# A change to a kernel

A Trainium2 kernel in raw Bass. Each change is traced through the code before it is run; then its result is given, and at the end why.

## The kernel

This version passes the check below. Parts that the changes do not touch are left out, as marked.

~~~python
from contextlib import ExitStack
import concourse.bass as bass
from concourse import mybir
F32 = mybir.dt.float32
F32R = mybir.dt.float32r
I32 = mybir.dt.int32
BF16 = mybir.dt.bfloat16
ACT = mybir.ActivationFunctionType
ALU = mybir.AluOpType
AX = mybir.AxisListType
P = 128
D = 128
C = 96
T = 1024
NT = T // P
HT = 512
S = 6404
SF = S // P
# ... lines 19 to 26 left out
E8 = 8
F = 512
NF = F // P
# ... lines 30 to 34 left out
NP = H // 2
# ... lines 36 to 40 left out
CLIP = 1e4 * HD8 ** 0.5
HUGE = 3e38
# ... lines 43 to 45 left out
VW = 64
# ... lines 47 to 90 left out
KWHEN = {5: ((0, 0), (0, 1), (0, 2), (0, 3)), 9: ((1, 0), (1, 1)), 10: ((1, 2), (1, 3))}
NSPLIT = 5
QSTORE = 6
# ... lines 94 to 99 stand in the diff
FROM1 = 41
INVERSE1 = {8 + 4 * k: k for k in range(8)}
SCALED1 = {22: 0, 38: 1}
# ... lines 103 to 106 left out
NCOLS = 19
# ... lines 108 to 111 left out
TRIPLES = {2: 1, 3: 0, 4: 1, 5: 0}
TURNED = {CENTRED: 2, CENTRED + 1: 1}
# ... lines 114 to 130 left out
FINISH_A = dict(moved=1, lengths=2, reciprocal=4, spread=5, weighted=7, output=8, residual=10, mean=11, centred=13, squares=13,
                variance=15, root=16, inverse=18, spread8=19, normal=21, scores=22, gates=23, choice=25, turned=42, shares=44)
FINISH_B = dict(moved=0, lengths=0, reciprocal=1, spread=1, weighted=2, output=2, residual=3, mean=3, centred=4, squares=4,
                variance=5, root=5, inverse=7, spread8=7, normal=8, scores=8, gates=8, choice=9, turned=13, shares=14)
# ... lines 135 to 138 left out
def build_program(nc, a):
    ctx = ExitStack()
    with ctx:
        at = {}
        def sb(name, shape, dt=F32):
            at[name] = (nc.sbuf_base + 31) // 32 * 32
            return ctx.enter_context(nc.sbuf_tensor(name, shape, dt))
# ... lines 146 to 149 left out
        ps = ctx.enter_context(nc.psum_tensor("ps", [P, 8, HT], F32))
        xT = sb("xT", [P, 2, HT])
        work = sb("work", [P, 4, 2, HT])
        z, t1, t2, t3 = (work[:, n] for n in range(4))
# ... lines 154 to 170 left out
        z8 = sb("z8", [P, 2, HT], BF16)
# ... lines 172 to 174 left out
        b1c = sb("b1c", [P, 2, E8 * NF])
        rb1 = sb("rb1", [P, 2, E8 * NF])
        b2c = sb("b2c", [P, 2, E8])
        brow = sb("brow", [P, E8])
        ebrow = sb("ebrow", [P, E16])
        ident = sb("ident", [P, P])
        ones = sb("ones", [P, P])
        ones_b = sb("ones_b", [P, P], BF16)
        mean_d = sb("mean_d", [P, P])
# ... lines 184 to 189 stand in the diff
        peak = sb("peak", [P, 2 * NC + 6])
        bnd = sb("bnd", [P, 8])
# ... lines 192 to 197 left out
        cpeak = sb("cpeak", [P, 2])
# ... lines 199 to 201 left out
        qo = kbf[:, 0:NP * T].rearrange("p (m h n) -> p m h n", m=NP, h=2)
# ... lines 203 to 227 left out
        BQ0, BO0, BQ2, BO2, BO1, GAM, BET, TEMP, SIN, SK, EPS, MODE = range(12)
# ... lines 229 to 231 left out
        wqk1 = vbuf[:, 0:2 * T].rearrange("p (m n) -> p m n", m=2)
# ... lines 233 to 281 left out
        def col(n):
            return cols[:, n:n + 1]
# ... lines 284 to 311 left out
        def since(name, count):
            return begun_at[name] + count
# ... lines 314 to 348 stand in the diff
                pe.matmul(ps[:, 2, 0:2 * P].rearrange("p (a n) -> p a n", a=2), mean_d[:, :],
                          ident[:, :].unsqueeze(1).to_broadcast([P, 2, P]), start=True, stop=True)
            def fill_gap7():
                pe.matmul(ps[:, 7, 0:2 * P].rearrange("p (a n) -> p a n", a=2), mean_d[:, :],
                          ident[:, :].unsqueeze(1).to_broadcast([P, 2, P]), start=True, stop=True)
            def layernorm(k):
                ln_mean(k)
                fill_gap()
                ln_var(k)
                ln_spread(k)
# ... lines 359 to 431 left out
            def key_norms(n, c):
                bank, at = norm_place(n, c)
# ... lines 434 to 486 left out
            def attention8(n, layer):
# ... lines 488 to 493 left out
                def projections1(g, half, jobs):
                    w = [w64[:, 2 * half + m, :] for m in range(2)]
                    bank = ps[:, 7 - half, :]
                    for m, c, p0, p1 in jobs:
# ... lines 498 to 508 left out
                        if m == 0:
# ... lines 510 to 512 left out
                            for at, k0, k1 in runs:
                                for j in range(G):
                                    cut = slice(32 * j, 32 * j + 32)
                                    mm = pe.matmul(bank[cut, at:at + k1 - k0], w[0][:, cut], ctxT[:, c0 + k0:c0 + k1], start=True, stop=True)
                        else:
                            for u in range(p0, p1, P):
                                for j in range(G):
                                    cut = slice(32 * j, 32 * j + 32)
# ... lines 521 to 529 left out
                def covariance(t):
                    pe.wait_ge(s["ccent_ready"], min(3, t // PIECE + 1) if t < SF else 4)
                    k = P if t < SF else TAIL
                    for j in range(C // 32):
                        cut = slice(32 * j, 32 * j + 32)
# ... lines 535 to 537 left out
                def values3(gh, c, p0, p1):
# ... lines 539 to 544 left out
                    for u in range(p0, p1, P):
                        for j in range(G):
                            cut = slice(32 * j, 32 * j + 32)
# ... lines 548 to 551 left out
                def keys_spread(g, c, p0, p1, bank):
                    c0, wd = CHUNKS[c]
                    p1 = min(p1, wd)
                    for j in range(G):
                        cut = slice(32 * j, 32 * j + 32)
# ... lines 557 to 559 left out
                def first_job(k, p0, p1):
# ... lines 561 to 571 left out
                    elif kind == "v":
                        t0, m = VG[c]
                        for u in range(p0 // P, min(p1 // P, m)):
                            for j in range(G):
                                cut = slice(32 * j, 32 * j + 32)
# ... lines 577 to 580 left out
                    else:
                        for j in range(G):
                            cut = slice(32 * j, 32 * j + 32)
# ... lines 584 to 639 left out
                def qk_tail(gh):
                    bank = (4 * SF + 2 * TURNED.get(gh, 0)) % (2 * RING)
# ... lines 642 to 645 left out
                def qk_triple(gh, u):
                    bank = (TRIPLES[gh] + u) % 2 * 3
# ... lines 648 to 714 left out
                def previous_sums(gh):
# ... lines 716 to 718 left out
                    for j in range(G):
                        cut = slice(32 * j, 32 * j + 32)
# ... lines 721 to 926 left out
            def experts8(m):
                def expert(i, u):
# ... lines 929 to 957 left out
                    mm.then_inc(s["eo_ready"], 1)
# ... lines 959 to 970 left out
            pe.wait_ge(s["x_ready"], half_of(0, 1))
# ... lines 972 to 979 left out
            layernorm(1)
            for h in range(2):
                pe.wait_ge(s["z_ready"], half_of(1, h))
# ... lines 983 to 987 left out
            for t in range(NT):
                pe.matmul(ps[:, 6, t * E16:t * E16 + E8], tok(t1, t), wT[:, 5, 0:E8], start=True, stop=True)
# ... lines 990 to 1006 stand in the diff
                pe.wait_ge(s["b1_prod"], p + 1)
                for h in range(2):
# ... lines 1009 to 1017 left out
                mm.then_inc(s["b1_sum"], 1)
            for p in range(NP):
# ... lines 1020 to 1025 stand in the diff
                    pair_squares(p - 1)
                if p >= 2:
                    pair_sums(p - 2)
# ... lines 1029 to 1035 stand in the diff
            def scores1(n, i, b, odd, both=False):
                t, h = i // 2, i % 2
                slot = n % RING1
                halves = range(2) if both else (h,)
                for k, (keys, queries) in enumerate(((k_high, q_high), (k_high, q_low), (k_low, q_high))):
                    for m in halves:
                        at = (t % 4) * P + (HD64 * m if both else 0)
                        for e in range(2):
                            head = slice(HD64 * e, HD64 * (e + 1))
# ... lines 1045 to 1135 left out
            def float8():
                pe.wait_ge(s["f8_ready"], 1)
                for h in range(2):
                    pe.matmul(ps[:, h, :], kernel8q[:, :], z8[:, h, :], start=True, stop=True).then_inc(s["f8_done"], 1)
# ... lines 1140 to 1161 left out
            ln_spread(4)
# ... lines 1163 to 1169 left out
            values8(1, 2, 1)
            spread_bound2()
# ... lines 1172 to 1187 stand in the diff
                mm = pe.matmul(ps[:, 6, t * E16:t * E16 + E8], tok(z, t), wr2[:, :], start=True, stop=True)
            mm.then_inc(s["g_proj"], 1)
            pe.wait_ge(s["gram_copied"], 4)
            experts8(1)
            keep_busy(3, 2)
            layernorm(7)
            pe.wait_ge(s["cov_copied"], 1)
            pe.wait_ge(s["gram_copied"], 4)
            for h in range(2):
                pe.wait_ge(s["z_ready"], half_of(7, h))
                pe.matmul(ps[:, h, :], wT[:, 0, :], z[:, h, :], start=True, stop=True).then_inc(s["q3_proj"], 1)
            keep_busy(1, 7)
            pe.wait_ge(s["q3_ready"], 2)
            for t in range(NT):
# ... lines 1202 to 1208 stand in the diff
            pe.wait_ge(s["q3_ready"], 3)
            pe.matmul(ps[:, 3, 0:1], ones[:, :], stat[:, 8:9], start=True, stop=True).then_inc(s["q3_proj"], 1)
            pe.matmul(ps[:, 5, :], cov[:, :], z[:, 1, :], start=True, stop=True).then_inc(s["q3_proj"], 1)
            pe.wait_ge(s["bound_in"], 3)
            pe.matmul(ps[:, 0, 0:P], bnd[:, 6:7].to_broadcast([P, P]), ident[:, :], start=True, stop=True).then_inc(s["bound_out"], 1)
            keep_busy(1, 7)
            pe.wait_ge(s["q3_ready"], 4)
            pe.matmul(ps[:, 3, 1:2], ones[:, :], stat[:, 1:2], start=True, stop=True).then_inc(s["q3_proj"], 1)
            keep_busy(3, 7)
            def scores3(bank, h, t):
# ... lines 1219 to 1241 left out
            def lengths_spread3(h):
                pe.wait_ge(s["rec_ready"], SUMS[3] + 1 + h)
                for t in range(4 * h, 4 * h + 4):
                    mm = pe.matmul(ps[:, 5, t % 4 * P:(t % 4 + 1) * P], ccol[:, 1, t:t + 1].to_broadcast([P, P]), ident[:, :],
                                   start=True, stop=True)
                mm.then_inc(s["den8"], 1)
            def output3(h):
                pe.wait_ge(s["o_done"], SUMS[3] + 3 + h)
                pe.matmul(ps[:, 3, :], wT[:, 2, :], t1[:, h, :], start=True, stop=True).then_inc(s["wo_ready"], 1)
            def mean8(h):
# ... lines 1252 to 1258 stand in the diff
            def spread8(h):
                pe.wait_ge(s["ln_rec"], half_of(8, h))
                for t in range(4 * h, 4 * h + 4):
                    mm = pe.matmul(ps[:, 5, t % 4 * P:(t % 4 + 1) * P], ccol[:, 1, t:t + 1].to_broadcast([P, P]), ident[:, :],
                                   start=True, stop=True)
                mm.then_inc(s["ln_spread"], 1)
            def gate_scores(h):
                pe.wait_ge(s["z_ready"], half_of(8, h))
# ... lines 1267 to 1349 left out
            def turn_out(h):
                pe.wait_ge(s["x_ready"], half_of(8, h))
# ... lines 1352 to 1372 left out
        def _(act):
            def load_table(k, func):
# ... lines 1375 to 1381 stand in the diff
                    act.wait_ge(s["ln_var"], half_of(k, h))
                    act.activation(ccol[:, 0, 4 * h:4 * h + 4], ps[:, var_bank[h], 0:4 * VW].rearrange("p (t w) -> p t w", w=VW)[:, :, 0],
                                   ACT.Sqrt, bias=col(EPS)).then_inc(s["ln_std"], 1)
            def layernorm(k):
                ln_sq(k)
                ln_std(k)
            def queries8():
                act.wait_ge(s["q_proj"], 1)
                act.activation(t1, ps[:, 0:2, :], ACT.Identity, bias=col(BQ0)).then_inc(s["q_split"], 1)
                act.activation(qs[:, 0, :].rearrange("p (h n) -> p h n", h=2).bitcast(F32R), ps[:, 0:2, :], ACT.Identity,
                               bias=col(BQ0)).then_inc(s["q_split"], 1)
                act.wait_ge(s["q_split"], 1)
                act.activation(t2b, t1, ACT.Square, scale=SHRINK).then_inc(s["norm_qsq"], 1)
            def values8(layer, c):
                t0, m = VG[c]
                act.wait_ge(s["v_proj"], CHUNKED[layer] + c + 1)
                act.activation(vx[:, t0:t0 + m, :, 0:HD8],
                               ps[:, 4 + c % 2, 0:m * P].rearrange("p (t h w) -> p t h w", t=m, h=H),
                               ACT.Copy).then_inc(s["v_copied"], 1)
            def keys8(between):
                for c in range(NC):
# ... lines 1403 to 1409 left out
                    act.activation(ksplit[c % NSPLIT][:, 0:wd].bitcast(F32R), ps[:, 6 + c % 2, 0:wd], ACT.Copy).then_inc(s["k_high"], 1)
# ... lines 1411 to 1429 left out
            def exps8_triples(gh, layer):
                flat = probs[:, :, :].rearrange("p r n -> p (r n)")
                def triple(i, v, last):
                    bank = (TRIPLES[gh] + v) % 2 * 3
# ... lines 1434 to 1439 left out
            def exps8_loop(layer, ready, base, triples=False):
# ... lines 1441 to 1445 left out
                for gh in range(2 * NG):
# ... lines 1447 to 1460 left out
                    act.wait_ge(s["av_done"], SF + (gh * ST + TILES[layer] + 1))
                    act.wait_ge(s[ready], gh * (2 * ST) + 2 * ST + base)
# ... lines 1463 to 1469 stand in the diff
                act.activation(ccol[:, 0, 4 * h:4 * h + 4],
                               ps[:, 3, 4 * h * VW:4 * (h + 1) * VW].rearrange("p (t w) -> p t w", w=VW)[:, :, 0],
                               ACT.Sqrt, bias=col(EPS)).then_inc(s["ln_std"], 1)
# ... lines 1473 to 1476 left out
            def finish3(h, at, func):
# ... lines 1478 to 1487 left out
                if CUT_AT[h][0] == at:
                    act.wait_ge(s["z_ready"], half_of(8, h))
                    act.activation(z_cut[h][0], z[:, h, :], ACT.Copy).then_inc(s["z_parts"], 1)
            def turned_copied(n):
                act.wait_ge(s["wt_turned"], n + 1)
                into = turned16[:, 0:3 * E16, :].rearrange("p (m e) n -> p m e n", m=3)[:, :, n - 1, :] if n else turned16[:, 3 * E16:, :]
                act.activation(into, ps[:, 4, 0:3 * P].rearrange("p (m n) -> p m n", m=3), ACT.Copy).then_inc(s["wt_copied"], 1)
            def hidden8(m, e, f):
                n = e + E8 * m
                act.wait_ge(s["h_ready"], n * NF + f + 1)
                if f == 0 and m:
                    act.wait_ge(s["eo_ready"], n + 2)
                act.activation(hid[:, f, :, :], ps[:, 2 * (f % 2):2 * (f % 2) + 2, :], ACT.Relu if m else ACT.Gelu,
                               bias=b1c[:, m, e * NF + f:e * NF + f + 1]).then_inc(s["hid_ready"], 1)
            def share_copied8(n, h):
# ... lines 1503 to 1505 left out
                act.activation(t3[:, h, :], ps[:, 6, :], ACT.Copy).then_inc(s["cb_copied"], 1)
            def hidden_high(e, f):
                act.wait_ge(s["hid_ready"], e * NF + f + 3)
                act.activation(hid_high[f], hid[:, f, :, :], ACT.Copy).then_inc(s["hid_high"], 1)
# ... lines 1510 to 1551 left out
            for g in range(1, NVG, 2):
                t0, m = VG[g]
                if g == 9:
                    act.wait_ge(s["sim_ready"], 1)
                    act.activation(stat[0:E8, 3:4], stat[0:E8, 2:3], ACT.Sqrt).then_inc(s["sim_root"], 1)
# ... lines 1557 to 1566 left out
            for h in range(2):
                act.wait_ge(s["z_ready"], half_of(1, h))
                act.activation(z_high[0][:, h, :], z[:, h, :], ACT.Copy).then_inc(s["z_parts"], 1)
            act.wait_ge(s["in_cols"], 16 * NCOLS)
# ... lines 1571 to 1579 left out
            act.activation(route[:, 0, 0:NT], ps[:, 6, 0:NT * E16].rearrange("p (t e) -> p t e", t=NT)[:, :, E8],
                           ACT.Sqrt).then_inc(s["route_act"], 1)
            load_table(2, ACT.Exp)
            act.wait_ge(s["route_in"], 1)
            act.activation(route[:, 2, 0:NT * E8], route[:, 1, 0:NT * E8], ACT.Exp).then_inc(s["route_act"], 1)
            load_table(1, ACT.Gelu)
            experts0()
            load_table(5, ACT.Sqrt)
            layernorm(2)
            act.wait_ge(s["gram_ready"], 1)
            for e in range(2):
                rows = slice(HD64 * e, HD64 * (e + 1))
                act.activation(gram[rows, :, rows],
                               ps[rows, 6:8, :].rearrange("p a (m n) -> p (a m) n", n=P)[:, :, rows], ACT.Copy)\
# ... lines 1594 to 1604 stand in the diff
                unit = p * PU + i
                b = u % BANKS1
                if p is not first_pair or u >= BUF1:
# ... lines 1608 to 1645 left out
            act.activation(t2b, ps[:, 0:2, :], ACT.Square, bias=col(BQ2)).then_inc(s["norm_qsq"], 1)
            act.wait_ge(s["q_proj"], 3)
            act.activation(klo[:, 1, HT:2 * HT], ps[:, 3, :], ACT.Identity, bias=bqs[:, 0:1])
            act.activation(klo[:, 0, HT:2 * HT].bitcast(F32R), ps[:, 3, :], ACT.Identity, scale=lane[:, 3:4], bias=bqs[:, 1:2])\
                .then_inc(s["k_high"], 1)
            act.activation(t1, ps[:, 0:2, :], ACT.Identity, bias=col(BQ2)).then_inc(s["k_high"], 1)
            for c in range(VEARLY):
                values8(2, c)
            load_table(3, ACT.Exp)
# ... lines 1655 to 1665 stand in the diff
                act.activation(z_high[1][:, h, :], z[:, h, :], ACT.Copy).then_inc(s["z_parts"], 1)
            act.wait_ge(s["route_in"], 2)
            act.activation(route[:, 2, 0:NT * E8], route[:, 1, 0:NT * E8], ACT.Exp).then_inc(s["route_act"], 1)
            load_table(5, ACT.Relu)
            experts8(1)
            load_table(5, ACT.Sqrt)
            layernorm(7)
            def query_high(h):
                act.activation(q_first[0:C, h, :], z[0:C, h, :], ACT.Copy).then_inc(s["part_high"], 1)
            def query_kept(h):
                act.wait_ge(s["part_high"], NC + h + 1)
                act.activation(q_second[C:P, h, :], q_first[0:32, h, :].bitcast(F32), ACT.Copy).then_inc(s["part_kept"], 1)
                for row in (32, 64):
                    act.activation(q_third[row - 32:row, h, :], q_first[row:row + 32, h, :].bitcast(F32), ACT.Copy).then_inc(s["part_kept"], 1)
            def query_rest(h):
                act.wait_ge(s["part_rest"], 4 * NC + 3 * h + 1)
                act.activation(q_first[C:P, h, :], q_second[0:32, h, :].bitcast(F32), ACT.Copy).then_inc(s["part_kept"], 1)
# ... lines 1683 to 1685 left out
            act.activation(t3b, z, ACT.Square).then_inc(s["b1_copied"], 1)
# ... lines 1687 to 1689 left out
            act.activation(stat[:, 11:12], ps[:, 3, 1:2], ACT.Sqrt, scale=1.0 / T, bias=col(EPS)).then_inc(s["sim_root"], 1)
# ... lines 1691 to 1746 left out
        def _(pool):
# ... lines 1748 to 1892 left out
            def first_parts(m, e, landed):
# ... lines 1894 to 1898 left out
                pool.tensor_tensor(w_low[m][u], whole, w_high[m][u].bitcast(F32), ALU.subtract).then_inc(s["w1_parts"], 1)
            def second_parts0(e):
# ... lines 1901 to 1905 left out
                pool.tensor_tensor(w2_low[u], whole, w2_high[u].bitcast(F32), ALU.subtract).then_inc(s["w2_parts"], 1)
# ... lines 1907 to 1917 left out
            def key_parts1(n):
                wd = width1(0, n % NC)
                whole, high = k_low[n % RING1][:, 0:wd], k_high[n % RING1][:, 0:wd]
                pool.wait_ge(s[f"kv_in{n % NLOAD}"], 32 * (n // NLOAD + 1))
                pool.tensor_copy(high, whole.bitcast(F32)).then_inc(s["k1_parts"], 1)
# ... lines 1923 to 1929 stand in the diff
                    pool.tensor_copy(q_high[p % 2][h], qo[:, p, h, :]).then_inc(s["q_copied"], 1)
                    pool.wait_ge(s["q_copied"], 2 * (p * 2 + h) + 1)
                    pool.tensor_tensor(q_low[p % 2][h], qo[:, p, h, :], q_high[p % 2][h].bitcast(F32), ALU.subtract)\
                        .then_inc(s["q_copied"], 1)
            def parts1(times):
                for n in range(EARLY, times * NP * NC):
                    key_parts1(n)
                    p, c = divmod(n - (times - 1) * NC, times * NC)
# ... lines 1938 to 1943 stand in the diff
            query_parts1(1, range(2))
            with pool.If(mode1 < 1):
# ... lines 1946 to 1951 left out
            def weight_parts16(n):
# ... lines 1953 to 1959 left out
                pool.tensor_tensor(cut16[n][:, 1], maps16[n], cut16[n][:, 0].bitcast(F32), ALU.subtract).then_inc(s["w1_parts"], 1)
# ... lines 1961 to 1963 left out
        def _(dve):
            steps = [0]
            def then(ins):
                steps[0] += 1
# ... lines 1968 to 1991 stand in the diff
                ln_out(k)
            def best(sc, E, K):
                shape = [P, NT, E, E]
                at = 4 * T
                cmp = flat[:, at:at + NT * E * E].rearrange("p (t e f) -> p t e f", t=NT, e=E)
                eq = flat[:, at + NT * E * E:at + 2 * NT * E * E].rearrange("p (t e f) -> p t e f", t=NT, e=E)
                other = sc.unsqueeze(2).to_broadcast(shape)
                own = sc.unsqueeze(3).to_broadcast(shape)
                earlier = before[:, 0:E, 0:E].unsqueeze(1).to_broadcast(shape)
# ... lines 2001 to 2057 left out
            def shift(layer, count, unit, scores, largest, least, mode):
                sub = s[f"shift_sub{layer}"]
                def subtract():
# ... lines 2061 to 2079 left out
                dve.tensor_copy(xT[:, h, :], ps[:, h, :]).then_inc(s["x_ready"], 1)
# ... lines 2081 to 2134 left out
            def key_norms(n, q):
                bank, at = norm_place(n, 4 * q)
# ... lines 2137 to 2170 left out
            def attention8(n, layer, bo):
# ... lines 2172 to 2238 left out
                def shifts8(p):
# ... lines 2240 to 2246 left out
                    def subtract():
                        dve.wait_ge(s["scores_ready"], unit + UNITS[layer] + 2)
                        dve.wait_ge(s[f"max_known{layer}"], p * 2 + 2)
                        for j in range(G):
                            band = slice(32 * j, 32 * j + 32)
                            ins = dve.scalar_tensor_tensor(out=scores[band], in0=scores[band], scalar=-CLIP if layer == 0 else -HUGE,
# ... lines 2253 to 2342 left out
            def weighted_last(m, bias, op0):
                n = E8 * m + E8 - 1
                for h in range(2):
                    ins = dve.scalar_tensor_tensor(out=t1[:, h, :], in0=ps[:, 4 + h, :], scalar=bias, in1=t3[:, h, :],
# ... lines 2347 to 2352 left out
                    dve.tensor_tensor(xT[:, h, :], xT[:, h, :], t1[:, h, :], ALU.add).then_inc(s["x_ready"], 1)
# ... lines 2354 to 2376 left out
            def experts8(m):
                for i in range(E8 // 2):
                    for u in range(2):
# ... lines 2380 to 2397 left out
                        else:
# ... lines 2399 to 2401 left out
                            dve.tensor_tensor(xT[:, :, :], xT[:, :, :], t1, ALU.add).then_inc(s["moe_acc"], 1)
# ... lines 2403 to 2432 left out
            def finish3(h, at):
                when = FINISH_B if h else FINISH_A
                if when["moved"] == at:
                    dve.wait_ge(s["av_done"], TILES[3] + RING + (h + 1) * ST)
                    then(dve.tensor_copy(t1[:, h, :], ps[:, 6 + h, :]))
                if when["reciprocal"] == at:
                    dve.wait_ge(s["den_ready"], H + 2 + h)
                    dve.reciprocal(ccol[:, 1, 4 * h:4 * h + 4], ps[:, 3, 4 * h:4 * h + 4]).then_inc(s["rec_ready"], 1)
                if when["weighted"] == at:
                    dve.wait_ge(s["den8"], 4 * NG + 1 + h)
                    dve.tensor_tensor(t1[:, h, :], t1[:, h, :], ps[:, 5, :], ALU.mult).then_inc(s["o_done"], 1)
                if when["residual"] == at:
# ... lines 2445 to 2457 stand in the diff
                    dve.wait_ge(s["z_ready"], half_of(8, h))
                    dve.wait_ge(s["z_parts"], 9 + 2 * h)
                    dve.tensor_tensor(z_cut[h][1], z[:, h, :], z_cut[h][0].bitcast(F32), ALU.subtract).then_inc(s["z_parts"], 1)
# ... lines 2461 to 2478 left out
            dve.tensor_tensor(t2, t1, t1, ALU.mult).then_inc(s["p_ready"], 1)
# ... lines 2480 to 2488 left out
            then(dve.reduce_max(tokens(1), r8(0), AX.X))
            dve.tensor_tensor(r8(1), r8(0), per_token(1, E8), ALU.subtract).then_inc(s["route_in"], 1)
# ... lines 2491 to 2493 left out
            then(dve.reduce_sum(tokens(2), r8(2), AX.X))
            then(dve.reciprocal(tokens(2), tokens(2)))
# ... lines 2496 to 2504 stand in the diff
                if p < NP:
                    dve.wait_ge(s["b1_r"], p + 1)
# ... lines 2507 to 2509 left out
                if p:
                    dve.wait_ge(s["b1_sum"], p)
                    dve.reduce_max(peak[:, p - 1:p], ps[:, 6:8, :], AX.XY).then_inc(s["b1_max"], 1)
# ... lines 2513 to 2551 left out
            def reciprocal_part1(p, k):
                h, cut = k // 4, slice(k % 4 * P, (k % 4 + 1) * P)
                dve.wait_ge(s["den_copied"], p + DENS[1] + 1)
                ins = dve.reciprocal(t2[:, h, cut], t2[:, h, cut])
# ... lines 2556 to 2639 left out
            for h in range(2):
                dve.wait_ge(s["wo_ready"], WOUT[1] + 1 + h)
                dve.scalar_tensor_tensor(out=xT[:, h, :], in0=ps[:, h, :], scalar=col(BO1), in1=xT[:, h, :],
                                         op0=ALU.add, op1=ALU.add).then_inc(s["x_ready"], 1)
            def operands8():
                dve.wait_ge(s["z_ready"], half_of(3, 1))
                to_float8(z8[:, :, :], z8[:, :, :], stat[:, 5:6], t1, t2).then_inc(s["f8_ready"], 1)
            def output8():
                for h in range(2):
# ... lines 2649 to 2651 left out
                    dve.tensor_tensor(xT[:, h, :], xT[:, h, :], z8[:, h, :], ALU.add).then_inc(s["x_ready"], 1)
# ... lines 2653 to 2672 left out
            dve.wait_ge(s["k_high"], NC + 2)
            dve.scalar_tensor_tensor(out=qh[:, 0, :], in0=klo[:, 1, HT:2 * HT], scalar=lane[:, 2:3], in1=klo[:, 0, HT:2 * HT],
# ... lines 2675 to 2692 stand in the diff
            then(dve.tensor_tensor(r8(6), r8(2), per_token(2, E8), ALU.mult))
            sel = best(r8(6), E8, 2)
            then(dve.tensor_tensor(r8(7), r8(6), sel, ALU.mult))
            then(dve.reduce_sum(stat[:, 23:24], picks[:, 0:E8], AX.X))
# ... lines 2697 to 2700 left out
            layernorm(7)
            def query_rest(h):
                dve.wait_ge(s["part_high"], NC + h + 1)
                dve.tensor_tensor(q_second[0:C, h, :], z[0:C, h, :], q_first[0:C, h, :].bitcast(F32), ALU.subtract).then_inc(s["part_rest"], 1)
# ... lines 2705 to 2712 left out
            dve.reduce_sum(stat[:, 8:9], ps[:, 2, 0:NT], AX.X).then_inc(s["q3_ready"], 1)
# ... lines 2714 to 2716 left out
            dve.reduce_max(bnd[:, 6:7], ps[:, 6, 0:NT], AX.X).then_inc(s["bound_in"], 1)
# ... lines 2718 to 2730 left out
            dve.reciprocal(stat[:, 12:13], stat[:, 11:12]).then_inc(s["sim_ready"], 1)
# ... lines 2732 to 2783 left out
                dve.tensor_tensor(xT[:, h, :], xT[:, h, :], ps[:, 4 + h, :], ALU.add).then_inc(s["x_ready"], 1)
# ... lines 2785 to 2798 left out
        def _(sp):
# ... lines 2800 to 2962 left out
            def experts8(m, l, free):
                sp.wait_ge(s["x_ready"], half_of(free - 1, 1))
                for e in range(E8):
                    u = e % 2
                    slot = experts_at[m][:, u * 2 * F:(u + 1) * 2 * F]
                    if m:
                        sp.wait_ge(s["eo_ready"], e + E8 * m + 1)
# ... lines 2970 to 2972 left out
                    if m == 0:
                        sp.wait_ge(s["eo_ready"], e + 1)
# ... lines 2975 to 2981 left out
                    if m == 0 and e >= 2:
                        for c in range(EARLY):
                            if c * (E8 - 2) // EARLY == e - 2:
# ... lines 2985 to 2994 stand in the diff
                attention1(1)
            with sp.Else():
# ... lines 2997 to 2999 left out
            into = a["out"].rearrange("o (p t) d -> (o p) t d", t=NT)
# ... lines 3001 to 3030 left out
~~~

## The check

Each version is built for the chip and then run in the instruction-level simulator with its race detector on. The run must end, and the outputs must be finite and agree with the reference within bounds. A version can fail by a data race, a semaphore race, a deadlock, NaN or inf, wrong values, a read of memory that it has not written, or a refusal by the build. The simulator fills memory that was never written with NaN and refuses most reads of bytes that still belong to an earlier tile.

## Change 1, to the kernel above

~~~diff
--- before.py
+++ after.py
@@ -94,6 +94,7 @@
 QLOAD = 8
 KFIRST = KPARTS[-1][0] * (HT // P) // RING * RING
 EARLY = 7
+BEFORE_NORM = 4
 RING1 = 7
 BUF1 = 6
 BANKS1 = 3
@@ -184,6 +185,7 @@
         dsel = sb("dsel", [P, P])
         before = sb("before", [P, E16, E16])
         ccol = sb("ccol", [P, 2, NT])
+        twin = sb("twin", [P, 2, NT])
         stat = sb("stat", [P, 32])
         cov = sb("cov", [P, P])
         heads = sb("heads", [P, 32], BF16)
@@ -314,35 +316,36 @@
         var_bank = (3, 1)
         def half_of(n, h):
             return 2 * n + h + 1
+        def measured(k, h):
+            return half_of(k if k < 6 else k - 1, h)
         def mode_of(engine, layer):
             engine.wait_ge(s["mode_set"], layer + 1)
             return engine.value_load(cols[0:1, MODE + layer:MODE + layer + 1].bitcast(I32), min_val=0, max_val=2)
         block = ctx.enter_context(nc.Block())
         @block.tensor
         def _(pe):
-            def ln_mean(k):
-                src = z if k == 6 else xT[:, :, :]
+            def ln_mean(k, between=None):
                 for h in range(2):
-                    if k == 6:
-                        pe.wait_ge(s["z_ready"], half_of(5, h))
-                    else:
-                        pe.wait_ge(s["x_ready"], half_of(k if k < 6 else k - 1, h))
-                    pe.matmul(ps[:, h, :], mean_d[:, :], src[:, h, :], start=True, stop=True).then_inc(s["ln_mean"], 1)
+                    pe.wait_ge(s["x_ready"], measured(k, h))
+                    pe.matmul(ps[:, h, :], mean_d[:, :], xT[:, h, :], start=True, stop=True).then_inc(s["ln_mean"], 1)
+                    if h == 0 and between:
+                        between()
             def keep_busy(count, bank):
                 for _ in range(count):
                     pe.matmul(ps[:, bank, :].rearrange("p (a n) -> p a n", a=4), mean_d[:, :],
                               ident[:, :].unsqueeze(1).to_broadcast([P, 4, P]), start=True, stop=True)
             def ln_var(k):
                 for h in range(2):
-                    pe.wait_ge(s["ln_sq"], 2 * k + h + 1)
+                    pe.wait_ge(s["ln_sq"], measured(k, h))
                     for t in range(4 * h, 4 * h + 4):
                         mm = pe.matmul(ps[:, var_bank[h], t % 4 * VW:(t % 4 + 1) * VW], tok(t2, t), mean_d[:, 0:VW], start=True, stop=True)
                     mm.then_inc(s["ln_var"], 1)
             def ln_spread(k):
+                factors, bank = (twin[:, 1, :], 4) if k == 6 else (ccol[:, 1, :], 0)
                 for h in range(2):
                     pe.wait_ge(s["ln_rec"], half_of(k, h))
                     for t in range(4 * h, 4 * h + 4):
-                        mm = pe.matmul(ps[:, h, (t % 4) * P:(t % 4 + 1) * P], ccol[:, 1, t:t + 1].to_broadcast([P, P]),
+                        mm = pe.matmul(ps[:, bank + h, (t % 4) * P:(t % 4 + 1) * P], factors[:, t:t + 1].to_broadcast([P, P]),
                                        ident[:, :], start=True, stop=True)
                     mm.then_inc(s["ln_spread"], 1)
             def fill_gap():
@@ -990,17 +993,21 @@
                 mm = pe.matmul(ps[:, 6, t * E16 + E8:t * E16 + E8 + 1], tok(t2, t), ones[:, 0:1], start=True, stop=True)
             mm.then_inc(s["g_proj"], 1)
             experts0()
-            keep_busy(3, 2)
-            layernorm(2)
-            pe.wait_ge(s["z_ready"], half_of(2, 1))
+            def key_gram(pairs):
+                for p in pairs:
+                    cut = slice(p * P, (p + 1) * P)
+                    mm = pe.matmul(ps[:, 6 + p // 4, (p % 4) * P:(p % 4 + 1) * P], wqk1[0:C, 0, cut], wqk1[0:C, 0, cut],
+                                   start=True, stop=True)
+                return mm
+            pe.wait_ge(s["in_qk1"], 16)
+            pe.wait_ge(s["cb_copied"], 2 * E8 + 1)
+            key_gram(range(NP - 2))
+            ln_mean(2, lambda: key_gram(range(NP - 2, NP)).then_inc(s["gram_ready"], 1))
             pe.wait_ge(s["piece_used"], 1)
-            pe.matmul(ps[:, 4, 0:P], cpeak[:, 0:1].to_broadcast([P, P]), ident[:, :], start=True, stop=True)
+            pe.matmul(ps[:, 4, 0:P], cpeak[:, 0:1].to_broadcast([P, P]), ident[:, :], start=True, stop=True).then_inc(s["gram_ready"], 1)
+            ln_var(2)
+            ln_spread(2)
             pe.wait_ge(s["in_qk1"], 32)
-            for p in range(NP):
-                cut = slice(p * P, (p + 1) * P)
-                mm = pe.matmul(ps[:, 6 + p // 4, (p % 4) * P:(p % 4 + 1) * P], wqk1[0:C, 0, cut], wqk1[0:C, 0, cut],
-                               start=True, stop=True)
-            mm.then_inc(s["gram_ready"], 1)
             def pair_squares(p):
                 pe.wait_ge(s["gram_copied"], 2)
                 pe.wait_ge(s["b1_copied"], p + 1)
@@ -1020,6 +1027,7 @@
                 if p >= 2:
                     pe.wait_ge(s["b1_copied"], p - 1)
                 for h in range(2):
+                    pe.wait_ge(s["z_ready"], half_of(2, h))
                     mm = pe.matmul(ps[:, 2 * (p % 2) + h, :], wqk1[:, 1, p * P:(p + 1) * P], z[:, h, :], start=True, stop=True)
                 mm.then_inc(s["b1_q"], 1)
                 if p:
@@ -1029,7 +1037,7 @@
             pair_squares(NP - 1)
             pair_sums(NP - 2)
             pair_sums(NP - 1)
-            pe.wait_ge(s["b1_copied"], NP)
+            pe.wait_ge(s["b1_copied"], NP + 1)
             mode1 = mode_of(pe, 1)
             def chunk_in(n):
                 pe.wait_ge(s["k1_parts"], 2 * (n + 1))
@@ -1172,16 +1180,12 @@
             values8(1, 2, 2)
             attention8(1, 2)
             layernorm(5)
-            ln_mean(6)
             pe.transpose(ps[:, 2, 0:P], wT[:, 1, :], ident[:, :]).then_inc(s["gram_ready"], 1)
-            fill_gap7()
-            ln_var(6)
-            fill_gap7()
             ln_spread(6)
             pe.wait_ge(s["in_cols"], 16 * NCOLS)
             pe.wait_ge(s["gram_copied"], 3)
             pe.matmul(ps[:, 2, P:2 * P], wT[:, 5, :], wk3[:, :], start=True, stop=True).then_inc(s["gram_ready"], 1)
-            for _ in range(4):
+            for _ in range(2):
                 fill_gap7()
             for t in range(NT):
                 pe.wait_ge(s["z_ready"], half_of(6, t // 4))
@@ -1202,7 +1206,7 @@
                 mm = pe.matmul(ps[:, 2, t:t + 1], tok(z, t), stat[:, 0:1], start=True, stop=True)
             mm.then_inc(s["q3_proj"], 1)
             pe.matmul(ps[:, 4, :], cov[:, :], z[:, 0, :], start=True, stop=True).then_inc(s["q3_proj"], 1)
-            pe.wait_ge(s["b1_copied"], NP + 1)
+            pe.wait_ge(s["b1_copied"], NP + 2)
             for t in range(NT):
                 mm = pe.matmul(ps[:, 6, t:t + 1], tok(t3b, t), ones_b[:, 0:1], start=True, stop=True)
             mm.then_inc(s["b1_sum"], 1)
@@ -1252,7 +1256,7 @@
                 pe.wait_ge(s["x_ready"], half_of(7, h))
                 pe.matmul(ps[:, 5, :], mean_d[:, :], xT[:, h, :], start=True, stop=True).then_inc(s["ln_mean"], 1)
             def variance8(h):
-                pe.wait_ge(s["ln_sq"], 2 * 8 + h + 1)
+                pe.wait_ge(s["ln_sq"], measured(8, h))
                 for t in range(4 * h, 4 * h + 4):
                     mm = pe.matmul(ps[:, 3, t * VW:(t + 1) * VW], tok(t2, t), mean_d[:, 0:VW], start=True, stop=True)
                 mm.then_inc(s["ln_var"], 1)
@@ -1375,7 +1379,7 @@
                 act.activation(warm[:, k:k + 1], ones[:, 0:1], func)
             def ln_sq(k):
                 for h in range(2):
-                    act.wait_ge(s["ln_cent"], 2 * k + h + 1)
+                    act.wait_ge(s["ln_cent"], measured(k, h))
                     act.activation(t2[:, h, :], t1[:, h, :], ACT.Square).then_inc(s["ln_sq"], 1)
             def ln_std(k):
                 for h in range(2):
@@ -1463,7 +1467,7 @@
                     act.activation(probs[:, r, 0:HT], ps[:, (4 * r + (2 * TURNED.get(gh, 0) if triples else 0)) % (2 * RING), :], ACT.Exp, scale=HD8 ** -0.5)\
                         .then_inc(s["exp_done"], 2)
             def squares8(h):
-                act.wait_ge(s["ln_cent"], 2 * 8 + h + 1)
+                act.wait_ge(s["ln_cent"], measured(8, h))
                 act.activation(t2[:, h, :], t1[:, h, :], ACT.Square).then_inc(s["ln_sq"], 1)
             def root8(h):
                 act.wait_ge(s["ln_var"], half_of(8, h))
@@ -1594,11 +1598,13 @@
                     .then_inc(s["gram_copied"], 1)
             for p in range(NP):
                 act.wait_ge(s["b1_q"], p + 1)
-                act.activation(qo[:, p, :, :], ps[:, 2 * (p % 2):2 * (p % 2) + 2, :], ACT.Copy)
+                if p < NP - 1:
+                    act.activation(qo[:, p, :, :], ps[:, 2 * (p % 2):2 * (p % 2) + 2, :], ACT.Copy)
                 if p >= 2:
                     act.wait_ge(s["b1_prod"], p)
                 act.activation((t2b, t3b)[p % 2], ps[:, 2 * (p % 2):2 * (p % 2) + 2, :], ACT.Copy)\
                     .then_inc(s["b1_copied"], 1)
+            act.activation(qo[:, NP - 1, :, :], ps[:, 2:4, :], ACT.Copy).then_inc(s["b1_copied"], 1)
             load_table(2, ACT.Exp)
             mode1 = mode_of(act, 1)
             def exp1(p, odd, i, u, ready, base):
@@ -1655,11 +1661,12 @@
             exps8(2)
             load_table(5, ACT.Sqrt)
             layernorm(5)
-            ln_sq(6)
-            act.wait_ge(s["gram_ready"], 2)
+            for h in range(2):
+                act.wait_ge(s["ln_var"], half_of(6, h))
+                act.activation(twin[:, 1, 4 * h:4 * h + 4], twin[:, 0, 4 * h:4 * h + 4], ACT.Sqrt, bias=col(EPS)).then_inc(s["ln_std"], 1)
+            act.wait_ge(s["gram_ready"], 3)
             act.activation(wT[:, 5, :], ps[:, 2, 0:P], ACT.Copy).then_inc(s["gram_copied"], 1)
-            ln_std(6)
-            act.wait_ge(s["gram_ready"], 3)
+            act.wait_ge(s["gram_ready"], 4)
             act.activation(wT[:, 0, :], ps[:, 2, P:2 * P], ACT.Copy).then_inc(s["gram_copied"], 1)
             for h in range(2):
                 act.wait_ge(s["z_ready"], half_of(6, h))
@@ -1923,7 +1930,7 @@
                 pool.wait_ge(s["k1_parts"], 2 * n + 1)
                 pool.tensor_tensor(whole, whole.bitcast(F32), high.bitcast(F32), ALU.subtract).then_inc(s["k1_parts"], 1)
             def query_parts1(p, halves):
-                pool.wait_ge(s["b1_copied"], p + 1)
+                pool.wait_ge(s["b1_copied"], p + 1 if p < NP - 1 else p + 2)
                 for h in halves:
                     if p >= 2:
                         pool.wait_ge(s["scores_ready"], UNITS[1] + (p - 1) * PU - 1 + h)
@@ -1938,6 +1945,8 @@
                     if c in (RING1, RING1 + 3) and 1 <= p < NP - 1:
                         query_parts1(p + 1, ((c - RING1) // 3,))
             for n in range(EARLY):
+                if n == BEFORE_NORM:
+                    pool.wait_ge(s["z_ready"], half_of(2, 1))
                 key_parts1(n)
             query_parts1(0, range(2))
             mode1 = mode_of(pool, 1)
@@ -1968,24 +1977,57 @@
                 ins.then_inc(s["dve_step"], 1)
                 dve.wait_ge(s["dve_step"], steps[0])
             def ln_center(k):
-                src = z if k == 6 else xT[:, :, :]
                 for h in range(2):
-                    dve.wait_ge(s["ln_mean"], 2 * k + h + 1)
-                    dve.tensor_tensor(t1[:, h, :], src[:, h, :], ps[:, h, :], ALU.subtract).then_inc(s["ln_cent"], 1)
+                    dve.wait_ge(s["ln_mean"], measured(k, h))
+                    dve.tensor_tensor(t1[:, h, :], xT[:, h, :], ps[:, h, :], ALU.subtract).then_inc(s["ln_cent"], 1)
             def ln_rec(k):
                 for h in range(2):
                     dve.wait_ge(s["ln_std"], half_of(k, h))
                     dve.reciprocal(ccol[:, 1, 4 * h:4 * h + 4], ccol[:, 0, 4 * h:4 * h + 4]).then_inc(s["ln_rec"], 1)
             def ln_out(k):
-                dve.wait_ge(s["ln_cent"], 2 * k + 2)
+                dve.wait_ge(s["ln_cent"], measured(k, 1))
                 for h in range(2):
-                    dve.wait_ge(s["ln_spread"], 2 * k + h + 1)
-                    ins = dve.tensor_tensor((z8 if k == 3 else z)[:, h, :], t1[:, h, :], ps[:, h, :], ALU.mult)
-                    if k == 6:
-                        then(ins)
-                        dve.wait_ge(s["in_cols"], 16 * NCOLS)
-                        ins = dve.tensor_scalar(z[:, h, :], z[:, h, :], col(GAM), col(BET), ALU.mult, ALU.add)
-                    ins.then_inc(s["z_ready"], 1)
+                    dve.wait_ge(s["ln_spread"], half_of(k, h))
+                    dve.tensor_tensor((z8 if k == 3 else z)[:, h, :], t1[:, h, :], ps[:, h, :], ALU.mult).then_inc(s["z_ready"], 1)
+            def twin_norms():
+                def lanes(n, h):
+                    return twin[:, n, 4 * h:4 * h + 4]
+                def variance(h):
+                    dve.wait_ge(s["ln_var"], half_of(5, h))
+                    then(dve.tensor_copy(lanes(0, h), ps[:, var_bank[h], 0:4 * VW].rearrange("p (t w) -> p t w", w=VW)[:, :, 0]))
+                def reciprocal(h):
+                    dve.wait_ge(s["ln_std"], half_of(5, h))
+                    dve.reciprocal(ccol[:, 1, 4 * h:4 * h + 4], ccol[:, 0, 4 * h:4 * h + 4]).then_inc(s["ln_rec"], 1)
+                def variance_after(h):
+                    dve.wait_ge(s["ln_rec"], half_of(5, h))
+                    then(dve.tensor_tensor(lanes(0, h), lanes(0, h), ccol[:, 1, 4 * h:4 * h + 4], ALU.mult))
+                    dve.tensor_tensor(lanes(0, h), lanes(0, h), ccol[:, 1, 4 * h:4 * h + 4], ALU.mult).then_inc(s["ln_var"], 1)
+                def factors(h):
+                    dve.wait_ge(s["ln_std"], half_of(6, h))
+                    then(dve.reciprocal(lanes(1, h), lanes(1, h)))
+                    dve.tensor_tensor(lanes(1, h), lanes(1, h), ccol[:, 1, 4 * h:4 * h + 4], ALU.mult).then_inc(s["ln_rec"], 1)
+                def first_out(h):
+                    dve.wait_ge(s["ln_spread"], half_of(5, h))
+                    dve.tensor_tensor(t2[:, h, :], t1[:, h, :], ps[:, h, :], ALU.mult).then_inc(s["z_ready"], 1)
+                ln_center(5)
+                then(dve.tensor_scalar(rb1[:, 0, :], b1c[:, 1, :], 0.0, None, ALU.max))
+                then(dve.reduce_sum(stat[:, 24:25], b2c[:, 1, :], AX.X))
+                variance(0)
+                reciprocal(0)
+                variance(1)
+                reciprocal(1)
+                variance_after(0)
+                variance_after(1)
+                factors(0)
+                dve.wait_ge(s["ln_cent"], measured(5, 1))
+                first_out(0)
+                factors(1)
+                first_out(1)
+                dve.wait_ge(s["in_cols"], 16 * NCOLS)
+                for h in range(2):
+                    dve.wait_ge(s["ln_spread"], half_of(6, h))
+                    then(dve.tensor_tensor(z[:, h, :], t1[:, h, :], ps[:, 4 + h, :], ALU.mult))
+                    dve.tensor_scalar(z[:, h, :], z[:, h, :], col(GAM), col(BET), ALU.mult, ALU.add).then_inc(s["z_ready"], 1)
             def layernorm(k):
                 ln_center(k)
                 ln_rec(k)
@@ -2445,13 +2487,13 @@
                     dve.wait_ge(s["wo_ready"], WOUT[3] + 1 + h)
                     dve.tensor_tensor(xT[:, h, :], xT[:, h, :], ps[:, 3, :], ALU.add).then_inc(s["x_ready"], 1)
                 if when["centred"] == at:
-                    dve.wait_ge(s["ln_mean"], 2 * 8 + h + 1)
+                    dve.wait_ge(s["ln_mean"], measured(8, h))
                     dve.tensor_tensor(t1[:, h, :], xT[:, h, :], ps[:, 5, :], ALU.subtract).then_inc(s["ln_cent"], 1)
                 if when["inverse"] == at:
                     dve.wait_ge(s["ln_std"], half_of(8, h))
                     dve.reciprocal(ccol[:, 1, 4 * h:4 * h + 4], ccol[:, 0, 4 * h:4 * h + 4]).then_inc(s["ln_rec"], 1)
                 if when["normal"] == at:
-                    dve.wait_ge(s["ln_cent"], 2 * 8 + h + 1)
+                    dve.wait_ge(s["ln_cent"], measured(8, h))
                     dve.wait_ge(s["ln_spread"], 2 * 8 + h + 1)
                     dve.tensor_tensor(z[:, h, :], t1[:, h, :], ps[:, 5, :], ALU.mult).then_inc(s["z_ready"], 1)
                 if CUT_AT[h][1] == at:
@@ -2496,9 +2538,8 @@
             dve.tensor_tensor(r8(7), r8(2), per_token(2, E8), ALU.mult).then_inc(s["comb_ready"], 1)
             experts0()
             layernorm(2)
-            dve.wait_ge(s["in_qk1"], 32)
             dve.memset(gram[0:HD64, :, HD64:P], 0.0)
-            dve.wait_ge(s["gram_ready"], 1)
+            dve.wait_ge(s["gram_ready"], 2)
             dve.reduce_max(cpeak[:, 1:2], ps[:, 4, 0:P], AX.X)
             dve.memset(gram[HD64:P, :, 0:HD64], 0.0).then_inc(s["b1_prod"], 1)
             for p in range(NP + 1):
@@ -2675,18 +2716,15 @@
                                      op0=ALU.mult, op1=ALU.add).then_inc(s["q_split"], 1)
             set_mode2()
             attention8(1, 2, BO2)
-            layernorm(5)
-            dve.wait_ge(s["z_ready"], half_of(5, 1))
-            then(dve.tensor_tensor(xT[:, :, :], xT[:, :, :], z, ALU.add))
-            then(dve.tensor_scalar(rb1[:, 0, :], b1c[:, 1, :], 0.0, None, ALU.max))
-            then(dve.reduce_sum(stat[:, 24:25], b2c[:, 1, :], AX.X))
-            layernorm(6)
+            twin_norms()
             tokens_low(1)
             dve.wait_ge(s["g_proj"], 2)
             logits = ps[:, 6, 0:NT * E16].rearrange("p (t e) -> p t e", t=NT)[:, :, 0:E8]
             then(dve.tensor_tensor(r8(0), logits, brow[:, :].unsqueeze(1).to_broadcast([P, NT, E8]), ALU.add))
             then(dve.reduce_max(tokens(1), r8(0), AX.X))
             dve.tensor_tensor(r8(1), r8(0), per_token(1, E8), ALU.subtract).then_inc(s["route_in"], 1)
+            dve.wait_ge(s["z_ready"], half_of(5, 1))
+            then(dve.tensor_tensor(xT[:, :, :], xT[:, :, :], t2, ALU.add))
             dve.wait_ge(s["route_act"], 3)
             then(dve.reduce_sum(tokens(2), r8(2), AX.X))
             then(dve.reciprocal(tokens(2), tokens(2)))
@@ -2985,10 +3023,12 @@
                                 keys_values1(c, 0, c)
             attention0()
             experts8(0, "L0_ffn_", 2)
-            sp.wait_ge(s["x_ready"], half_of(2, 1))
             for m, (name, n) in enumerate((("Wk", C), ("Wq", D))):
+                sp.wait_ge(s["eo_ready"], E8 + 1 + m)
+                if m:
+                    sp.wait_ge(s["in_qk1"], 16)
                 sp.dma_start(wqk1[0:n, m, :], a["L1_xattn_" + name]).then_inc(s["in_qk1"], 16)
-            sp.wait_ge(s["b1_copied"], NP)
+            sp.wait_ge(s["b1_copied"], NP + 1)
             sp.dma_start(wo8, a["L1_xattn_Wo"].rearrange("(m p) n -> p m n", p=P)).then_inc(s["in_qk1"], 16)
             mode1 = mode_of(sp, 1)
             with sp.If(mode1 < 1):
~~~

### Trace

1. Hunks in order.
- `BEFORE_NORM = 4`; new SBUF `twin` [P, 2, NT].
- `measured(k, h)`; `ln_mean` loses k=6 and gains `between`; `ln_var` waits `measured`; `ln_spread(6)` reads `twin[:,1]` and writes banks 4, 5.
- PE near norm 2: `key_gram` (banks 6, 7, reads `wqk1[:,0]`) moves ahead of `ln_mean(2)`, its last two pairs into it as `between`; `gram_ready` gains one increment; `keep_busy(3, 2)` and the `z_ready` wait go.
- PE pair loop: `z_ready` wait per half; `b1_copied` waits NP+1, NP+2.
- PE norm 6: mean, variance and four of six fillers removed.
- ACT: `measured` waits; last `qo` copy moved, with one more `b1_copied`; Sqrt on `twin`; `gram_ready` 3, 4.
- POOL: `b1_copied` p+2 for the last pair; `z_ready` wait at n=4.
- DVE: `twin_norms`; `in_qk1` wait before the `gram` memsets removed; residual add moved, reads t2.
- SP: `wqk1` loads wait `eo_ready` 9, 10; second load waits `in_qk1` 16.

2. Counts of `ln_mean`, `ln_cent`, `ln_sq`. Norms 0 to 5 give 12. Norm 6 no longer increments them. Norm 7 gives 13, 14 = `measured(7,h)` = half_of(6,h); norm 8 gives 15, 16 = `measured(8,h)`. `x_ready` for k=7 was already half_of(6,h). All agree.

3. Counts of `ln_var`, `ln_std`, `ln_rec`, `ln_spread`, `z_ready` keep half_of. `ln_var`: PE gives 11, 12, DVE `variance_after` gives 13, 14. Could DVE's increment meet a wait for 12? `variance_after(0)` follows `variance(1)`, which waited `ln_var` ≥ 12, so 13 comes after. `ln_std` 13, 14 come from the ACT Sqrt on `twin`; `ln_rec` 13, 14 from `factors`; `z_ready` 11, 12 from `first_out`, 13, 14 from the affine op. No cycle forms: `factors(0)` needs `ln_std` 13, which needs `ln_var` 13; `first_out(0)` needs `ln_spread` 11, which needs `ln_rec` 11; `ln_spread(6)` h=1 needs `factors(1)`, issued before the final loop.

4. Values. With v = var(x), r = 1/sqrt(v+eps), z5 = t1·r has mean zero and variance v·r². `twin[:,0]` = v·r·r, `twin[:,1]` = r/sqrt(v·r²+eps), so z6 = t1·`twin[:,1]`, then GAM, BET. This matches norm 6 of z5. The residual adds t2 = z5 as before.

5. `twin` ordering. Lane 0 is written by `then(tensor_copy)`, then a `then` multiply, then the multiply carrying `ln_var`, which ACT waits on. Lane 1 is written by ACT (`ln_std`), inverted under `then`, scaled with `ln_rec`, which PE waits on. `ccol[:,1]` reads follow `wait_ge(ln_rec, half_of(5,h))`. Each byte has a writer before its reader.

6. Do DVE `variance(h)` and ACT `ln_std(5)` collide in a variance bank? `var_bank = (3, 1)`. For h=0, PE writes `ps[:, 3, 0:4*VW]` and raises `ln_var` to 11. ACT runs `act.wait_ge(s["ln_var"], half_of(k, h))` = 11 and its Sqrt reads `ps[:, 3, 0:4*VW]` column 0 of each group, all 128 partitions. DVE runs `dve.wait_ge(s["ln_var"], half_of(5, h))` = 11 and `tensor_copy` reads the same addresses. Both are released by one increment. DVE's wait on `ln_std` 11 sits in `reciprocal(0)`, after the copy, and ACT waits on nothing from the copy. For h=1 both wait 12 and read bank 1; `ln_std` ≥ 11 covers only ACT's bank 3 read. The Trainium skill, "PSUM — Partial Sum Buffer", states that any two engines on the same bank and quadrant at once collide, ScalarE read against VectorE read included, and that colliding readers mostly get wrong data. No printed line orders these two pairs: a bank conflict, structurally present on every build.

7. Does PE's `ln_spread(5)` overwrite bank 1 under `variance(1)`? It waits `ln_rec` 12 from `reciprocal(1)`, issued after the `then` of `variance(1)`. Closed. `ln_spread(6)` writes banks 4, 5 after `ln_rec` 13; earlier readers of those banks in `attention8` are in left-out lines. The final multiply waits `ln_spread` half_of(6,h).

8. t2 as the home of z5. `first_out(h)` writes `t2[:,h]` after `ln_spread` 11+h; PE's `ln_var(5)` reads of t2 carried `ln_var` 11, 12, both waited on by DVE. The read waits `z_ready` 12. Between them lies `tokens_low(1)`, whose body is left out. `best` uses `flat` from offset 4·T and comes after the add. The writes to `z` now come without norm 5's chain, but after `ln_spread` 13, far past PE's earlier uses of `z` in queue terms.

9. `gram_ready`. 1 from the last gram matmul (inside `between`), 2 from the `cpeak` matmul, 3 from the transpose, 4 from the `wk3` matmul. ACT waits 1 for banks 6:8, DVE waits 2 for bank 4, ACT later waits 3 and 4. The Trainium skill, "TensorE: Matmul & The Clock Gate", says matmuls complete in program order, so increment 1 covers pairs 0 to NP−1. Consistent.

10. Early `key_gram` in banks 6, 7. `share_copied8` reads `ps[:, 6, :]` and increments `cb_copied`; PE waits 2·E8+1 = 17. The total of `cb_copied` and the readers of bank 7 in `experts0` are left out. The `cpeak` matmul into bank 4 lost its `z_ready` wait but follows `ln_mean(2)` h=1, which waits `x_ready` 6; `weighted_last` reads banks 4+h before the add that increments `x_ready`, so that read is plausibly covered.

11. SP loads. `wqk1` aliases `vbuf[:, 0:2*T]`; the loads now wait `eo_ready` 9 and 10 instead of `x_ready` 6. What else lives in those bytes during `experts0` is left out. Wk must reach 16 before Wq is issued, so `in_qk1` ≥ 16 means Wk alone and ≥ 32 means both. The `wo8` load waits `b1_copied` NP+1, after PE passed its wait for 32. The removed DVE wait `in_qk1` 32 matters only if `gram` aliases those bytes; its definition is not printed.

12. `b1_copied`. Loop gives 1..NP, the moved `qo` copy gives NP+1, the `t3b` Square gives NP+2. With p = NP−1 odd, the banks are 2:4, as the moved copy reads; ACT has already waited `b1_q` NP. POOL waits p+2 = NP+1 for the last pair, PE and SP wait NP+1, the later PE wait is NP+2. These agree. The pair matmuls now wait `z_ready` 5, 6 themselves, replacing the removed wait.

13. POOL's wait at n=4 on `z_ready` 6 only delays `key_parts1`; DVE's `layernorm(2)` needs `ln_spread` from PE, which needs `piece_used` 1, whose producer is left out.

14. Weighing. Counts, values and deadlock checks close on printed lines, except where steps 10, 11 and 13 name left-out lines. The one fault shown is step 6: ACT and DVE read banks 3 and 1 off the same `ln_var` value with no order between them. It is met at norm 5, and nothing earlier is shown to fail. The aliasing places in steps 10 and 11 would also surface as races. A pass would need read-against-read across engines to go unreported. The forecast is a PSUM bank conflict reported as a data race.

Verdict before the run: it fails with a data race (chance of passing: 27 in 100).

### Result

The version failed with a data race.

~~~text
PsumBankConflict: PSUM bank conflict (core 0): Activation READ(ps) and the earlier DVE READ(ps) both use PSUM bank 3, partitions 0-31, and nothing orders them: the earlier instruction is DVE instruction #1648 and engine Activation is only synchronized with DVE instructions through #1645.
Prior Instruction I-64960 : DVE TensorCopy wait:S[ln_var]>=11 out=[dt.float32@twin_set:[[16, 128], [1, 4]]] in=[dt.float32@ps_set+1536:[[4096, 128], [64, 4]]]  update:S[dve_step]++1
Current Instruction I-50772 : ACT Activation wait:S[ln_var]>=11 out=[dt.float32@ccol_set:[[16, 128], [1, 4]]] in=[dt.float32@ps_set+1536:[[4096, 128], [64, 4]], dt.float32@cols_set+10:[[16, 128], [1, 1]], 1, 0] func=ActivationFunctionType.Sqrt  update:S[ln_std]++1
~~~

## Trying a fix

Step 6 found it: TensorCopy #1648 is `variance(0)`, the Activation is `ln_std(5)`, both released by `ln_var` 11 on bank 3; DVE is known only through #1645. Bank 1 repeats it. `variance(h)` must wait for `ln_std`, which `reciprocal(h)` awaits next anyway.

~~~diff
--- before.py
+++ after.py
@@ -1994,5 +1994,5 @@
                     return twin[:, n, 4 * h:4 * h + 4]
                 def variance(h):
-                    dve.wait_ge(s["ln_var"], half_of(5, h))
+                    dve.wait_ge(s["ln_std"], half_of(5, h))
                     then(dve.tensor_copy(lanes(0, h), ps[:, var_bank[h], 0:4 * VW].rearrange("p (t w) -> p t w", w=VW)[:, :, 0]))
                 def reciprocal(h):
~~~

Each DVE copy now follows the ACT Sqrt of its own bank, and PE's writes reach DVE through ACT's `ln_var` wait. `variance(1)` still precedes `ln_rec` 12, so bank 1 is not overwritten early. No count changes and ACT waits on nothing new, so no cycle forms. The remaining risk is a hidden fault in left-out lines: `tokens_low(1)` against t2, banks 4 and 5, or the bytes of `wqk1` and `gram`. A pass is more likely than not. Chance of passing: 77 in 100.

The patched version passed the check.

The run confirms that both copies are now ordered with ACT's reads; the patched version was not run on a chip. It is a cure: `variance(h)` gives up only its start on `ln_var`, beside the Sqrt of the same bank. The change is kept, and no printed line shows another place to mend. The forecast's risks in `tokens_low(1)`, in banks 4 and 5 and in the bytes of `wqk1` and `gram` rest on left-out lines.

## Why change 1 failed

The rule comes from the Trainium skill, "PSUM — Partial Sum Buffer": two engines may not access one bank and quadrant at once, ScalarE read against VectorE read included.

The Sqrt also stands in the passing kernel; there no printed DVE line read that variance, only `ccol` after `ln_std`.

A chip would be harmed when the two short reads overlap: the page gives `PSUM_COLLISION`, status 1004, and mostly wrong data for colliding readers (not run).

The trace in hindsight. Step 6 decided it, for both halves. Its second pair, bank 1 at count 12, is not reported; the patched version orders it by the same changed wait.

Steps 7, 8, 10, 11 and 13 rested on left-out lines (the readers of banks 4 and 5 in `attention8`, `tokens_low`, `flat`, the `cb_copied` total, `vbuf` and `gram` aliasing, `piece_used`), and step 12 took NP−1 as odd although H is not printed. The patched version keeps those lines, so the checker finds no fault there; that settles nothing about the chip.

To carry over. When a change adds an access to a PSUM bank and quadrant that another engine also reads or writes, check that one access starts only after the other has completed; two waits on the same producer count do not order them.
